# A change to a kernel

A Trainium2 kernel in Tile for eight cores. Each change is traced through the code before it is run; then its result is given, and at the end why.

## The inputs

From the reference program:

~~~python
kernel_name = 'mk_seq_preln_d1_jaxref_r8_ea6a46'
_drawn_inputs = setup_float32
def setup_float32(seed: int=0):
    np.random.seed(seed)
    _w = jnp.asarray
    def _L0_attn_setup():
        import jax, jax.numpy as jnp
        import numpy as np
        NQ, NKV, HD, SW = (32, 8, 64, 64)
        QM = NQ // NKV
        def _rope_tables(L):
            inv_freq = (1.0 / 1024.0) ** jnp.linspace(0.0, 1.0, HD // 4)
            inv_freq = jnp.concatenate([inv_freq, jnp.zeros(HD // 4)])
            theta = jnp.arange(L, dtype=jnp.float32)[:, None] * inv_freq[None, :]
            return (jnp.cos(theta), jnp.sin(theta))
        def _apply_rope(x, cos, sin):
            x1, x2 = jnp.split(x, 2, axis=-1)
            return jnp.concatenate([x1 * cos + x2 * sin, -x1 * sin + x2 * cos], axis=-1)
        key = jax.random.key(0)
        k1, k2, k3 = jax.random.split(key, 3)
        B, L, D = (1, 256, 256)
        x = jax.random.normal(k1, (B, L, D), jnp.float32)
        W_qkv = jax.random.normal(k2, (D, (NQ + 2 * NKV) * HD), jnp.float32) * 0.02
        W_out = jax.random.normal(k3, (NQ * HD, D), jnp.float32) * 0.02
        s = jnp.zeros((1, NKV, QM), jnp.float32)
        return {'x': x, 'W_qkv': W_qkv, 'W_out': W_out, 's': s}
    _L0_attn_in = _L0_attn_setup()
    def _L0_ffn_setup():
        import math
        import jax, jax.numpy as jnp
        import numpy as np
        NUM_EXPERTS = 8
        TOP_K = 2
        CAP_FACTOR = 1.25
        D_MODEL = 256
        D_HIDDEN = 1024
        B, S = (4, 256)
        key = jax.random.key(0)
        ks = jax.random.split(key, 6)
        x = jax.random.normal(ks[0], (B, S, D_MODEL), dtype=jnp.float32)
        gating_w = jax.random.normal(ks[1], (D_MODEL, NUM_EXPERTS), dtype=jnp.float32) * (1.0 / math.sqrt(D_MODEL))
        w1 = jax.random.normal(ks[2], (NUM_EXPERTS, D_MODEL, D_HIDDEN), dtype=jnp.float32) * (1.0 / math.sqrt(D_MODEL))
        b1 = jnp.zeros((NUM_EXPERTS, D_HIDDEN), dtype=jnp.float32)
        w2 = jax.random.normal(ks[3], (NUM_EXPERTS, D_HIDDEN, D_MODEL), dtype=jnp.float32) * (1.0 / math.sqrt(D_HIDDEN))
        b2 = jnp.zeros((NUM_EXPERTS, D_MODEL), dtype=jnp.float32)
        return {'x': x, 'gating_w': gating_w, 'w1': w1, 'b1': b1, 'w2': w2, 'b2': b2}
    _L0_ffn_in = _L0_ffn_setup()
    _d = {'L0_attn_x': _L0_attn_in['x'], 'L0_attn_W_qkv': _L0_attn_in['W_qkv'], 'L0_attn_W_out': _L0_attn_in['W_out'], 'L0_attn_s': _L0_attn_in['s'], 'L0_ffn_gating_w': _L0_ffn_in['gating_w'], 'L0_ffn_w1': _L0_ffn_in['w1'], 'L0_ffn_b1': _L0_ffn_in['b1'], 'L0_ffn_w2': _L0_ffn_in['w2'], 'L0_ffn_b2': _L0_ffn_in['b2']}
    _x0 = _d['L0_attn_x']
    _d['L0_attn_x'] = jax.random.normal(jax.random.fold_in(jax.random.key(0), 1), (4, 512, 256), dtype=_x0.dtype)
    del _x0
    return _d
def setup_float32(seed=0):
    import zlib
    import numpy as np
    out = dict(_drawn_inputs(seed))
    spreads = {'L0_attn_s': (0.0, 0.1), 'L0_ffn_b1': (0.0, 0.1), 'L0_ffn_b2': (0.0, 0.1)}
    factors = {}
    for name, (base, spread) in spreads.items():
        noise = np.random.default_rng([zlib.crc32(name.encode()), seed]).standard_normal(out[name].shape)
        drawn = base * np.exp(spread * noise) if base else spread * noise
        out[name] = jnp.asarray(drawn.astype(out[name].dtype))
    for name, factor in factors.items():
        out[name] = (out[name] * factor).astype(out[name].dtype)
    return out
def setup_inputs():
    return {k: jnp.asarray(v).astype(jnp.bfloat16) for k, v in setup_float32(0).items()}
~~~

## The kernel

This version passes the check below. Parts that the changes do not touch are left out, as marked.

~~~python
from contextlib import ExitStack
import numpy as np
import ml_dtypes
import concourse.tile as tile
import concourse.bass as bass
from concourse import mybir
from concourse.libnrt import PhysicalAddress, get_dma_mask_from_physical, logical_to_physical_core_id
F32 = mybir.dt.float32
BF16 = mybir.dt.bfloat16
I32 = mybir.dt.int32
U32 = mybir.dt.uint32
ALU = mybir.AluOpType
ACT = mybir.ActivationFunctionType
AX = mybir.AxisListType
GROUPS = [list(range(8))]
S = 96
SU = 16
SI = S // SU
CAP = 640.0
H = SI // 2
def input_shard_spec():
    return {"L0_attn_x": (("core_a", "core_b"), "hbm", None)}
def _shared_consts():
    p = np.arange(128)
    ident = np.eye(128)
    tri = (p[:, None] < p[None, :]).astype(np.float64)
    ones = np.ones((128, 128))
    trim = tri - 256.0 * ident
    i8 = np.broadcast_to(np.arange(8), (128, 8))
    q = np.arange(256)
    m0 = 1.0 - ((q[None, :] >= p[:, None]) & (q[None, :] < p[:, None] + 64))
    iota = np.broadcast_to(np.repeat(np.arange(S) - 256.0, 8), (128, S * 8))
    return np.concatenate([ident, trim, ones, m0, i8, iota], axis=1).astype(ml_dtypes.bfloat16)
def _core_consts():
# ... lines 35 to 43 left out
        mask = np.ones((128, 64), np.float32)
# ... lines 45 to 50 left out
    return out
def bc(ap, dim, n):
    a = ap.unsqueeze(dim)
    shape = list(a.shape)
    shape[dim] = n
    return a.to_broadcast(shape)
def kernel(tc: tile.TileContext, ins: dict, outs: list) -> None:
# ... lines 58 to 63 left out
    V, A, G, PE = nc.vector, nc.scalar, nc.gpsimd, nc.tensor
    sconst = nc.inline_tensor(_shared_consts(), name="sconst")
    cconst = nc.inline_tensor(_core_consts(), name="cconst")
    with ExitStack() as es:
        const = es.enter_context(tc.tile_pool(name="const", bufs=1))
        big = es.enter_context(tc.tile_pool(name="big", bufs=1))
        work = es.enter_context(tc.tile_pool(name="work", bufs=2))
        small = es.enter_context(tc.tile_pool(name="small", bufs=2))
        PS = bass.MemoryType.PSUM
        ps_o = es.enter_context(tc.tile_pool(name="ps_o", bufs=2, space=PS))
        ps_m = es.enter_context(tc.tile_pool(name="ps_m", bufs=2, space=PS))
        scores = es.enter_context(ExitStack())
        ps_s = scores.enter_context(tc.tile_pool(name="ps_s", bufs=2, space=PS))
        A.preload_act_table_set("natural_log_exp_and_others")
        xt = big.tile([128, 2, 256], BF16, name="xt")
        nc.sync.dma_start(out=xt[:], in_=x_flat.rearrange("(t p) d -> p t d", p=128))
        cst = const.tile([128, 648], BF16, name="cst")
        nc.scalar.dma_start(out=cst[:], in_=sconst[:, 0:648])
        ident, trim, ones, m0 = (cst[:, 0:128], cst[:, 128:256], cst[:, 256:384], cst[:, 384:640])
        i8 = cst[:, 640:648]
        wq = big.tile([128, 2, 3072], BF16, name="wq")
# ... lines 85 to 88 left out
        cc_t = const.tile([128, 200], F32, name="cc_t")
# ... lines 90 to 92 left out
        wo = big.tile([128, 16, 256], BF16, name="wo")
        sink = const.tile([128, 32], BF16, name="sink")
        nc.scalar.dma_start(out=sink[:], in_=s_in.rearrange("o g m -> (o g m)").unsqueeze(0).to_broadcast([128, 32]))
        gwb = const.tile([128, 2, 8], BF16, name="gwb")
        nc.scalar.dma_start(out=gwb[:], in_=gw.rearrange("(k p) e -> p k e", p=128))
        w1s = big.tile([128, 2, 1024], BF16, name="w1s")
        w2s = big.tile([128, 8, 256], BF16, name="w2s")
        b1b = const.tile([128, 8], BF16, name="b1b")
        b2b = const.tile([128, 256], BF16, name="b2b")
        iota = const.tile([128, S * 8], BF16, name="iota")
        def late_loads():
            for t in (wo[:, 0, 0:1], w1s[:, 0, 0:1], w2s[:, 0, 0:1], iota[:, 0:1], b1b[:, 0:1], b2b[:, 0:1]):
                G.tensor_copy(t, vf[:, 0, 0, 0:1])
            nc.sync.dma_start(out=wo[:], in_=wout.rearrange("(b p) n -> p b n", p=128))
            nc.sync.dma_start(out=iota[:], in_=sconst[:, 648:648 + S * 8])
            nc.sync.dma_start(out=w1s[:], in_=w1[bass.ds(pid, 1), :, :].rearrange("o (k p) h -> p (o k) h", p=128))
            nc.sync.dma_start(out=w2s[:], in_=w2[bass.ds(pid, 1), :, :].rearrange("o (k p) h -> p (o k) h", p=128))
            nc.sync.dma_start(out=b1b[:], in_=b1[bass.ds(pid, 1), :].rearrange("o (k p) -> p (o k)", p=128))
            nc.sync.dma_start(out=b2b[:], in_=b2[bass.ds(pid, 1), :].to_broadcast([128, 256]))
            G.tensor_copy(b1f[:], b1b[:])
        epsc = const.tile([128, 1], F32, name="epsc")
        G.memset(epsc[:], 1e-5)
        warm = const.tile([128, 512], BF16, name="warm")
        G.memset(warm[:], 0.0)
        def rstd_of(mv, n, name, r=None):
            if r is None:
                r = small.tile([128, n], F32, name="rs" + name)
            ln = small.tile([128, n], F32, name="ln" + name)
            A.activation(ln[:], mv[:, :, 1], ACT.Ln, bias=epsc[:])
            A.activation(r[:], ln[:], ACT.Exp, scale=-0.5)
            return r
        def stats(src, mv):
            st = small.tile([128, 6], F32, name="bnst", bufs=4)
            V.bn_stats(st[:], src)
            V.bn_aggr(mv, st[:])
        qTa = big.tile([128, 4, 4, 256], BF16, name="qTa")
        qT = [qTa[:, j, :, :] for j in range(4)]
        kTo, kTf = (big.tile([128, 4, 256], BF16, name="kT" + n) for n in "of")
        vo, vf = (big.tile([128, 2, 8, 65], BF16, name="v" + n) for n in "of")
        aT = big.tile([128, 16, 256], BF16, name="aT")
        xnT = big.tile([128, 2, 256], BF16, name="xnT")
        G.memset(vo[:, :, :, 64:65], 1.0)
        def k_tile(kt):
            return (kTo, kTf)[kt // 2][:, :, (kt % 2) * 128:(kt % 2 + 1) * 128]
        def v_tile(kt):
            return (vo, vf)[kt // 2][:, kt % 2, :, :]
        den_all = big.tile([128, 8, 2, 4], F32, name="den_all")
        esink = const.tile([128, 32], F32, name="esink")
        m3 = const.tile([128, 64], BF16, name="m3")
        cs_v = cc_t[:, 0:128].rearrange("p (t c f j) -> p t c f j", t=2, c=2, f=2)
        def ln_tiles(ts, name):
            mv = small.tile([128, len(ts), 2], F32, name="mv" + name)
            for i, t in enumerate(ts):
                stats(xt[:, t, :], mv[:, i, :])
            r = rstd_of(mv, len(ts), name)
            xn = [work.tile([128, 256], BF16, name="xn") for t in ts]
            for i, t in enumerate(ts):
                V.tensor_scalar(xn[i][:], xt[:, t, :], mv[:, i, 0:1], r[:, i:i + 1], ALU.subtract, ALU.mult)
            return xn
        def ln_transpose(xn):
            for t in range(2):
                pt = ps_m.tile([128, 2, 128], BF16, name="pt", tag="m")
                for k in range(2):
                    PE.transpose(pt[:, k, :], xn[t][:, k * 128:(k + 1) * 128], ident)
                (A.copy if t == 0 else V.tensor_copy)(xnT[:, :, t * 128:(t + 1) * 128], pt[:])
        def project(pp, t, w):
            for k in range(2):
                PE.matmul(pp, lhsT=xnT[:, k, t * 128:(t + 1) * 128], rhs=w(k), start=(k == 0), stop=(k == 1))
        def q_cols(j, mp):
            return lambda k: wq[:, k, j * 512:(j + 1) * 512].rearrange("p (g m d) -> p m g d", g=2, m=4)[:, 2 * mp:2 * mp + 2, :, :]
        def rope(pp, nh, name, pass_eng, evac=None):
            r = work.tile([128, 2, nh * 64], BF16, name="r" + name)
            t1 = work.tile([128, 2, nh, 2, 16], BF16, name="t1" + name)
            t2 = work.tile([128, 2, nh, 2, 16], BF16, name="t2" + name)
            view = lambda ap: ap.rearrange("p t (h f r j) -> p t h f r j", h=nh, f=2, r=2, j=16)
            v16 = lambda ap: ap.rearrange("p t (g r j) -> p t g r j", r=2, j=16)
            if evac is not None:
                evac(r[:], pp)
                src = r[:]
            else:
                src = pp
            v, rv = view(src), view(r[:])
            cs, sn = cs_v[:, :, 0, :, :], cs_v[:, :, 1, :, :]
            V.tensor_tensor(t1[:], v[:, :, :, :, 0, :], bc(cs, 2, nh), ALU.mult)
            for f in range(2):
                V.tensor_tensor(t2[:, :, :, f, :], v[:, :, :, 1 - f, 0, :], bc(sn[:, :, f, :], 2, nh), ALU.mult)
            if evac is None:
                for pe_, ts in pass_eng:
                    pe_(v16(r[:])[:, ts, :, 1, :], v16(src)[:, ts, :, 1, :])
            V.tensor_tensor(rv[:, :, :, :, 0, :], t1[:], t2[:], ALU.add)
            return r
        def each_t(f):
            return [(f, 0), (f, 1)]
        def both_t(f):
            return [(f, slice(0, 2))]
        def heads_T(pt, r, nb):
            for b in range(nb):
                for t in range(2):
                    PE.transpose(pt[:, b, t, :], r[:, t, b * 128:(b + 1) * 128], ident)
        def do_v(t, copy):
            pp = ps_o.tile([128, 512], F32, name="pv", tag="o")
            project(pp[:], t, lambda k: wq[:, k, 2560:3072])
            copy(vo[:, t, :, 0:64], pp[:].rearrange("p (h d) -> p h d", h=8))
        def q_proj(j, mp, pass_eng):
            pp = ps_m.tile([128, 2, 256], F32, name="pp", tag="m")
            for t in range(2):
                project(pp[:, t, :], t, q_cols(j, mp))
            return rope(pp[:], 4, "q", pass_eng)
        def q_trans(j, mp, r):
            pt = ps_m.tile([128, 2, 2, 128], BF16, name="ptq", tag="m")
            heads_T(pt, r, 2)
            V.tensor_copy(qTa[:, j, 2 * mp:2 * mp + 2, :], pt[:].rearrange("p m t c -> p m (t c)"))
        def score(j, mp, kt, eng=None):
            sc = ps_s.tile([128, 2, 2, 256], F32, name="sc", tag="sc")
            for g in range(2):
                PE.matmul(sc[:, g, :, :], lhsT=k_tile(kt)[g * 64:(g + 1) * 64, j, :],
                          rhs=qT[j][g * 64:(g + 1) * 64, 2 * mp:2 * mp + 2, :], start=True, stop=True)
            pe = work.tile([128, 4, 256], BF16, name="pe%d" % kt)
            A.activation(pe[:], sc[:].rearrange("p a b q -> p (a b) q"), ACT.Exp, scale=0.125)
            if kt == 0:
                (eng or G).tensor_tensor(pe[:, :, 0:192], pe[:, :, 0:192], bc(m0[:, 0:192], 1, 4), ALU.mult)
            elif kt == 1:
                (eng or G).tensor_tensor(pe[:, :, 128:256], pe[:, :, 128:256], bc(m0[:, 0:128], 1, 4), ALU.mult)
            elif kt == 3:
                (eng or G).tensor_tensor(pe[:, :, 0:64], pe[:, :, 0:64], bc(m3[:], 1, 4), ALU.mult)
            return pe
        acc = big.tile([128, 2, 256], F32, name="acc")
        class Av:
            def __init__(self, n, j, mp, P):
                self.n, self.j, self.mp, self.P, self.at = n, j, mp, P, [None, None]
            def av(self, qt):
                j, mp, P = self.j, self.mp, self.P
                o = ps_o.tile([128, 4, 65], F32, name="o", tag="o")
                for g in range(2):
                    for mm in range(2):
                        for kt in range(4):
                            PE.matmul(o[:, g * 2 + mm, :], lhsT=P[kt][:, g * 2 + mm, qt * 128:(qt + 1) * 128],
                                      rhs=v_tile(kt)[:, 2 * j + g, :], start=(kt == 0), stop=(kt == 3))
                den = den_all[:, self.n, qt, :]
                es_v = esink[:].rearrange("p (j g m) -> p j g m", j=4, g=2)[:, j, :, 2 * mp:2 * mp + 2]
                V.tensor_tensor(den.rearrange("p (g m) -> p g m", g=2),
                                o[:, :, 64].rearrange("p (g m) -> p g m", g=2), es_v, ALU.add)
                rd = small.tile([128, 4], F32, name="rd")
                V.reciprocal(rd[:], den)
                self.at[qt] = at = work.tile([128, 4, 64], BF16, name="at", bufs=4)
                V.tensor_tensor(at[:], o[:, :, 0:64], bc(rd[:], 2, 64), ALU.mult)
            def tr(self, qts=(0, 1), copy=None):
                n = len(qts)
                pa = ps_m.tile([128, 2, n, 128], BF16, name="pa", tag="m")
                for i, qt in enumerate(qts):
                    for g in range(2):
                        PE.transpose(pa[:, g, i, :], self.at[qt][:, 2 * g:2 * g + 2, :].rearrange("p a d -> p (a d)"), ident)
                dst = aT[:].rearrange("p (j g m) q -> p j g m q", j=4, g=2)[:, self.j, :, self.mp, qts[0] * 128:(qts[-1] + 1) * 128]
                (copy or V.tensor_copy)(dst, pa[:].rearrange("p g q c -> p g (q c)"))
        def outproj(blocks, first, qts=(0, 1)):
            y = ps_m.tile([128, 2, 256], F32, name="y", tag="m")
            for qt in qts:
                for i, b in enumerate(blocks):
                    PE.matmul(y[:, qt, :], lhsT=aT[:, b, qt * 128:(qt + 1) * 128], rhs=wo[:, b, :],
                              start=(i == 0), stop=(i == len(blocks) - 1))
            q0, q1 = qts[0], qts[-1] + 1
            V.tensor_tensor(acc[:, q0:q1, :], y[:, q0:q1, :], xt[:, q0:q1, :] if first else acc[:, q0:q1, :], ALU.add)
        its = [(j, mp) for j in range(4) for mp in range(2)]
        blk = lambda j, mp: [4 * j + mp, 4 * j + 2 + mp]
        identf = const.tile([128, 128], F32, name="identf")
        G.tensor_copy(identf[:], ident)
        gwf = const.tile([128, 2, 8], F32, name="gwf")
        G.tensor_copy(gwf[:], gwb[:])
        i8f = const.tile([128, 8], F32, name="i8f")
        G.tensor_copy(i8f[:], i8)
        onesf = const.tile([128, 128], F32, name="onesf")
        G.memset(onesf[:], 1.0 / 256.0)
        b1f = const.tile([128, 8], F32, name="b1f")
        gc = const.tile([128, 2, 8], F32, name="gc")
        gc2 = const.tile([128, 2, 2, 8], BF16, name="gc2")
        woT = big.tile([128, 2, 8, 128], BF16, name="woT")
        wg = big.tile([128, 8, 2, 8], BF16, name="wg")
        wgf = big.tile([128, 8, 8], F32, name="wgf")
        def gate_centre():
            pg = ps_m.tile([128, 8], F32, name="pg", tag="m")
            for k in range(2):
                PE.matmul(pg[:], lhsT=onesf[:], rhs=gwf[:, k, :], start=(k == 0), stop=(k == 1))
            V.tensor_tensor(gc[:], gwf[:], bc(pg[:], 1, 2), ALU.subtract)
            V.tensor_copy(gc2[:, :, 0, :], gc[:])
            V.tensor_tensor(gc2[:, :, 1, :], gc[:], gc2[:, :, 0, :], ALU.subtract)
        def wo_transpose(h):
            pw_ = ps_m.tile([128, 2, 4, 128], BF16, name="pw_", tag="m")
            for i in range(4):
                for k in range(2):
                    PE.transpose(pw_[:, k, i, :], wo[:, 8 + 4 * h + i, k * 128:(k + 1) * 128], ident)
            V.tensor_copy(woT[:, :, 4 * h:4 * h + 4, :], pw_[:])
        def gate_wo():
            pwg = ps_o.tile([128, 8, 2, 8], F32, name="pwg", tag="o")
            for i in range(8):
                for k in range(2):
                    PE.matmul(pwg[:, i, :, :], lhsT=woT[:, k, i, :], rhs=gc2[:, k, :, :], start=(k == 0), stop=(k == 1))
            V.tensor_copy(wgf[:], pwg[:, :, 1, :])
            V.tensor_tensor(wgf[:], pwg[:, :, 0, :], wgf[:], ALU.add)
            V.tensor_copy(wg[:, :, 0, :], wgf[:])
            V.tensor_tensor(wg[:, :, 1, :], wgf[:], wg[:, :, 0, :], ALU.subtract)
        x2 = acc
        ahl = big.tile([128, 2, 2, 256], BF16, name="ahl")
        x2T = big.tile([128, 2, 256], F32, name="x2T")
        lgp = big.tile([128, 2, 8], F32, name="lgp")
        lg = big.tile([128, 2, 8], F32, name="lg")
        mx = big.tile([128, 2, 8], F32, name="mx")
        mv2 = big.tile([128, 2, 2], F32, name="mv2")
        rstd2 = big.tile([128, 2], F32, name="rstd2")
        M = big.tile([128, 2, 8], BF16, name="M")
        nb = big.tile([128, 2, 256], BF16, name="nb")
        poss = big.tile([128, 2, 8], BF16, name="poss")
        D = [big.tile([128, SI, SU, 8], BF16, name="D%d" % t) for t in range(2)]
        cnt = big.tile([128, 8], F32, name="cnt")
        send = [big.tile([128, 2, 8, S // 2], BF16, name="send%d" % h) for h in range(2)]
        ok = big.tile([128, 64], BF16, name="ok")
        okl = big.tile([128, 64], BF16, name="okl")
        fl = big.tile([128, 1], I32, name="fl")
        def x2_transpose(t):
            pn = ps_m.tile([128, 2, 128], F32, name="pn", tag="m")
            for k in range(2):
                PE.transpose(pn[:, k, :], x2[:, t, k * 128:(k + 1) * 128], identf[:])
            V.tensor_copy(x2T[:, :, t * 128:(t + 1) * 128], pn[:])
        def x2_logits(dst, t):
            pl = ps_m.tile([128, 8], F32, name="pl", tag="m")
            for k in range(2):
                PE.matmul(pl[:], lhsT=x2T[:, k, t * 128:(t + 1) * 128], rhs=gc[:, k, :], start=(k == 0), stop=(k == 1))
            V.tensor_copy(dst[:, t, :], pl[:])
        def norm2(t):
            V.tensor_scalar(nb[:, t, :], x2[:, t, :], mv2[:, t, 0:1], rstd2[:, t:t + 1], ALU.subtract, ALU.mult)
        def slots(flagged):
            pos = ps_o.tile([128, 2, 8], F32, name="pos", tag="o")
# ... lines 324 to 327 left out
            pc = ps_o.tile([128, 72], F32, name="pc", tag="o")
            for t in range(2):
                PE.matmul(pc[:, 0:8], lhsT=ones, rhs=M[:, t, :], start=(t == 0), stop=(t == 1))
            if flagged:
                PE.matmul(pc[:, 8:72], lhsT=ones, rhs=ok[:], start=True, stop=True)
                with nc.allow_low_precision("a sum of small whole numbers"):
                    V.tensor_reduce(fl[:], pc[:], AX.X, ALU.add)
            A.copy(cnt[:], pc[:, 0:8])
        def build_D(t):
            iov = iota[:].rearrange("p (i u e) -> p i u e", u=SU, e=8)
            V.tensor_tensor(D[t][:], iov, bc(bc(poss[:, t, :], 1, SU), 1, SI), ALU.is_equal)
        allr = [[big.tile([128, 4, 256], BF16, name="allr%d_%d" % (f, t)) for t in range(2)] for f in range(2)]
        def warm_up(n, pool=ps_s, tag="sc"):
            pw = pool.tile([128, 512], F32, name="pw", tag=tag)
            for i in range(n):
                PE.matmul(pw[:], lhsT=warm[:, 0:128], rhs=warm[:], start=True, stop=True)
        def hop(src, dst):
            ps, pd = (logical_to_physical_core_id(c, node, trn_type="TRN2") for c in (src, dst))
            return get_dma_mask_from_physical(ps, pd), PhysicalAddress.from_phys(pd)
        def exchange():
            nonlocal node
            pieces = [(kTo[:, 0, :], kTf[:, 0, :]), (vo[:], vf[:]), (kTo[:, 1:4, :], kTf[:, 1:4, :])]
            with tc.collective(replica_groups=GROUPS, shared_outs=[d for _, d in pieces], sems=4) as cc:
                passed = cc.remote_sem_update_broadcast(cc.sems[3]).ins
                for arm in tc.SwitchCoreId([mybir.EngineType.Pool]):
                    node = arm.node_id_4 & 1
                    me = arm.logical % 8
                    other = arm.logical - me + (me ^ 1)
                    mask, pa = hop(arm.logical, other)
                    for i, (src, dst) in enumerate(pieces):
                        cc.remote_dma(dst, src, remote_sem=cc.sems[i], pid=pa.pnc, routing_id=pa.rid, dma_engine_mask=mask)
                    for i, (src, dst) in enumerate(pieces):
                        cc.wait_inc(cc.sems[i], bin(mask).count("1"), acquire=[dst])
                cc.wait_inc(cc.sems[3], passed.remote_sem_inc(), acquire=[vf[:]])
        node = 0
        with tc.manual_schedule(engines={mybir.EngineType.PE}):
            warm_up(6)
            xa = ln_tiles((0, 1), "a")
            ln_transpose(xa)
            pk0 = ps_m.tile([128, 2, 128], F32, name="pk0", tag="m")
            for t in range(2):
                project(pk0[:, t, :], t, lambda k: wq[:, k, 2048:2176])
            rk0 = rope(pk0[:], 2, "k0", both_t(V.tensor_copy))
            pp0 = ps_m.tile([128, 2, 256], F32, name="pp", tag="m")
            for t in range(2):
                project(pp0[:, t, :], t, q_cols(0, 0))
            rq = rope(pp0[:], 4, "q", None, evac=A.copy)
            pp1 = ps_s.tile([128, 2, 2, 256], F32, name="pp1", tag="sc")
            for t in range(2):
                project(pp1[:, 0, t, :], t, q_cols(0, 1))
            do_v(0, A.copy)
            pkr = ps_s.tile([128, 2, 512], F32, name="pkr", tag="sc")
            for t in range(2):
                project(pkr[:, t, 0:384], t, lambda k: wq[:, k, 2176:2560])
            do_v(1, A.copy)
            ptk = ps_m.tile([128, 2, 128], BF16, name="ptk", tag="m")
            heads_T(ptk[:].unsqueeze(1), rk0, 1)
            V.tensor_copy(kTo[:, 0, :], ptk[:].rearrange("p t c -> p (t c)"))
            q_trans(0, 0, rq)
            G.tensor_copy(m3[:], cc_t[:, 128:192])
            A.activation(esink[:], sink[:], ACT.Exp)
            rq = rope(pp1[:, 0, :, :], 4, "q", None, evac=A.copy)
            rkr = rope(pkr[:, :, 0:384], 6, "kr", None, evac=A.copy)
            avs = []
            pend_q = None
            for n, (j, mp) in enumerate(its):
                P = [None] * 4
                for idx, kt in enumerate((0, 1, 2, 3) if n == 0 else (3, 0, 1, 2)):
                    P[kt] = score(j, mp, kt, eng=V if n in (0, 7) else None)
                    if n == 0:
                        if idx == 0:
                            q_trans(0, 1, rq)
                            ptr = ps_o.tile([128, 3, 2, 128], BF16, name="ptr", tag="o")
                            heads_T(ptr, rkr, 3)
                            V.tensor_copy(kTo[:, 1:4, :], ptr[:].rearrange("p j t c -> p j (t c)"))
                        elif idx == 1:
                            exchange()
                            late_loads()
                    if idx == 0 and 0 < n < 7:
                        pend_q = q_proj(*its[n + 1], both_t(V.tensor_copy))
                    if idx == 0:
                        if n >= 2:
                            avs[n - 2].tr()
                        if n == 7:
                            for a in allr[0] + allr[1]:
                                G.tensor_copy(a[:, 0, 0:1], P[kt][:, 0, 0:1])
                                G.memset(a[:], 0.0)
                            x2_transpose(0)
                            x2_transpose(1)
                    if idx == 1:
                        if n:
                            avs[n - 1].av(0)
                    elif idx == 2:
                        if n:
                            avs[n - 1].av(1)
                        if 0 < n < 7:
                            q_trans(*its[n + 1], pend_q)
                        if n == 7:
# ... lines 426 to 428 left out
                            V.tensor_tensor(ahl[:, 1, :, :], acc[:], ahl[:, 0, :, :], ALU.subtract)
                    elif idx == 3:
                        if n == 1:
                            gate_centre()
# ... lines 433 to 437 left out
                        if n in (3, 4, 5, 6):
                            jj = (n - 3) // 2
                            outproj(blk(jj, 0) + blk(jj, 1), first=(jj == 0), qts=((n - 3) % 2,))
                avs.append(Av(n, j, mp, P))
            y3 = ps_s.tile([128, 2, 512], F32, name="y3", tag="sc")
            def y3_add(t, blocks, start=False, stop=False):
                for i, b in enumerate(blocks):
                    PE.matmul(y3[:, t, 0:256], lhsT=aT[:, b, t * 128:(t + 1) * 128], rhs=wo[:, b, :],
                              start=start and i == 0, stop=stop and i == len(blocks) - 1)
            for t in range(2):
                y3_add(t, range(8, 12), start=True)
            avs[6].tr()
        dv = den_all[:].rearrange("p n q m -> p (n q m)")
        with tc.manual_schedule(engines={mybir.EngineType.PE, mybir.EngineType.DVE, mybir.EngineType.Activation}):
            last = avs[7]
            last.av(0)
            last.av(1)
            G.tensor_scalar(okl[:], dv, 1e-20, -1.0, ALU.is_ge, ALU.mult)
            G.tensor_scalar(ok[:], dv, 1e25, None, ALU.is_le)
            G.tensor_tensor(ok[:], ok[:], okl[:], ALU.mult)
            plw = ps_s.tile([128, 2, 512], F32, name="plw", tag="sc")
            def logits_add(t, blocks, start=False, stop=False):
                for i, b in enumerate(blocks):
                    for hl in range(2):
                        PE.matmul(plw[:, t, 0:8], lhsT=aT[:, b, t * 128:(t + 1) * 128], rhs=wg[:, b - 8, hl, :],
                                  start=start and i == 0 and hl == 0, stop=stop and i == len(blocks) - 1 and hl == 1)
# ... lines 464 to 481 left out
            sts = [small.tile([128, 6], F32, name="bnst", bufs=4) for t in range(2)]
# ... lines 483 to 490 left out
            nmr = small.tile([128, 1], F32, name="nmr")
# ... lines 492 to 498 left out
        with tc.If(safe > 512 - 8192), tc.tile_pool(name="fb", bufs=1) as fb:
            neg = [fb.tile([128, 512], F32, name="neg%d" % t) for t in range(2)]
            m3p = fb.tile([128, 128], BF16, name="m3p")
# ... lines 502 to 505 left out
            for t, kt, src in ((0, 0, m0[:, 0:128]), (1, 0, m0[:, 128:256]), (1, 1, m0[:, 0:128]), (0, 3, m3p[:])):
                pm = ps_m.tile([128, 128], BF16, name="pm", tag="m")
# ... lines 508 to 511 left out
            kc = fb.tile([128, 512], BF16, name="kc")
            vc = fb.tile([128, 4, 2, 64], BF16, name="vc")
            sj = fb.tile([128, 2, 4], F32, name="sj")
            qj = fb.tile([128, 4, 256], BF16, name="qj")
            woj = fb.tile([128, 4, 256], BF16, name="woj")
            atj = fb.tile([128, 2, 2, 4, 64], BF16, name="atj")
            aTj = fb.tile([128, 4, 256], BF16, name="aTj")
            qc = fb.tile([128, 256], BF16, name="qc")
            one = lambda ap: ap.rearrange("p o c -> p (o c)")
            with tc.For_i(0, 4, 1) as j:
# ... lines 522 to 529 left out
                with tc.For_i(0, 4, 1) as m:
                    A.copy(qc[:], one(qj[:, bass.ds(m, 1), :]))
                    for qt in range(2):
                        for g in range(2):
                            sp = ps_s.tile([128, 512], F32, name="sp", tag="sc")
                            PE.matmul(sp[:], lhsT=qc[g * 64:(g + 1) * 64, qt * 128:(qt + 1) * 128],
                                      rhs=kc[g * 64:(g + 1) * 64, :], start=True, stop=True)
                            sm = fb.tile([128, 512], F32, name="sm", bufs=2)
                            V.tensor_tensor(sm[:], sp[:], neg[qt][:], ALU.add)
                            ng = fb.tile([128, 1], F32, name="ng", bufs=2)
# ... lines 540 to 543 left out
                            pf_ = fb.tile([128, 512], BF16, name="pf_", bufs=2)
                            dn_ = fb.tile([128, 2], F32, name="dn_", bufs=2)
                            A.activation(pf_[:], sm[:], ACT.Exp, bias=ng[:], scale=0.125, accum_out=dn_[:, 0:1])
                            A.activation(dn_[:, 1:2], sh, ACT.Exp, bias=ng[:])
                            rf_ = fb.tile([128, 1], F32, name="rf_", bufs=2)
                            V.tensor_tensor(rf_[:], dn_[:, 0:1], dn_[:, 1:2], ALU.add)
                            V.reciprocal(rf_[:], rf_[:])
                            pp_ = ps_m.tile([128, 4, 128], BF16, name="pp_", tag="m")
                            for kt in range(4):
                                PE.transpose(pp_[:, kt, :], pf_[:, kt * 128:(kt + 1) * 128], ident)
                            pT = fb.tile([128, 4, 128], BF16, name="pT", bufs=2)
                            V.tensor_copy(pT[:], pp_[:])
                            of = ps_o.tile([128, 64], F32, name="of", tag="o")
# ... lines 557 to 559 left out
                paj = ps_m.tile([128, 4, 2, 128], BF16, name="paj", tag="m")
# ... lines 561 to 564 left out
                yj = ps_m.tile([128, 2, 256], F32, name="yj", tag="m")
                for t in range(2):
                    for b in range(4):
                        PE.matmul(yj[:, t, :], lhsT=aTj[:, b, t * 128:(t + 1) * 128], rhs=woj[:, b, :], start=(b == 0), stop=(b == 3))
                V.tensor_tensor(acc[:], acc[:], yj[:], ALU.add)
            ix = fb.tile([128, 2, 8], U32, name="ix")
            ixf = fb.tile([128, 2, 8], F32, name="ixf")
            o1 = fb.tile([128, 2, 8], F32, name="o1")
            o2 = fb.tile([128, 2, 8], F32, name="o2")
# ... lines 574 to 579 left out
            V.tensor_copy(ixf[:], ix[:])
            V.tensor_tensor(o1[:], bc(i8f[:], 1, 2), bc(ixf[:, :, 0], 2, 8), ALU.is_equal)
            V.tensor_tensor(o2[:], bc(i8f[:], 1, 2), bc(ixf[:, :, 1], 2, 8), ALU.is_equal)
            V.tensor_tensor(M[:], o1[:], o2[:], ALU.add)
            slots(False)
            rstd_of(mv2, 2, "d", rstd2)
# ... lines 586 to 589 left out
        ps_f = es.enter_context(tc.tile_pool(name="ps_f", bufs=4, space=PS))
        E3 = {mybir.EngineType.PE, mybir.EngineType.DVE, mybir.EngineType.Activation}
        with tc.manual_schedule(engines=E3):
            pbs = [[ps_f.tile([128, 512], F32, name="pb", tag="f") for dt in range(2)] for h in range(2)]
            def pb_mm(t, h, dt):
                PE.matmul(pbs[h][dt][:, 0:H * 128], lhsT=nb[:, t, dt * 128:(dt + 1) * 128],
                          rhs=D[t][:, h * H:(h + 1) * H, :, :].rearrange("p i u e -> p (i u e)"),
                          start=(t == 0), stop=(t == 1))
# ... lines 598 to 600 left out
            for h in range(2):
                for dt in range(2):
                    pb_mm(1, h, dt)
                    (V.tensor_copy if dt == 0 else A.copy)(
                        send[h][:, dt, :, :].rearrange("p e (i u) -> p e i u", u=SU),
                        pbs[h][dt][:, 0:H * 128].rearrange("p (i u e) -> p e i u", i=H, e=8))
            warm_up(8, ps_f, "f")
        recv = [big.tile([128, 2, 8, S // 2], BF16, name="recv%d" % h) for h in range(2)]
        rcnt = big.tile([128, 8, 8], F32, name="rcnt")
        with tc.collective(replica_groups=GROUPS, shared_outs=[recv[0][:], recv[1][:], rcnt[:]], sems=3) as cc:
            i1 = cc.remote_dma_broadcast_einops(rcnt[:], cnt[:], remote_sem=cc.sems[2], repeat="R p f -> S p R f")
            i0 = [cc.remote_dma_broadcast_einops(recv[d][:], send[d][:], remote_sem=cc.sems[d],
                                                 rearrange="R P d S F -> S P d R F") for d in range(2)]
            cc.wait_inc(cc.sems[2], i1, acquire=[rcnt[:]])
            for d in range(2):
                cc.wait_inc(cc.sems[d], i0[d], acquire=[recv[d][:]])
        ngm = big.tile([128, 2], F32, name="ngm")
        V.scalar_tensor_tensor(ngm[:], mx[:, :, 0], -1.0, rstd2[:], ALU.mult, ALU.mult)
        ex = big.tile([128, 2, 8], F32, name="ex")
        z = big.tile([128, 2], F32, name="z")
        for t in range(2):
            A.activation(ex[:, t, :], lg[:, t, :], ACT.Exp, bias=ngm[:, t:t + 1], scale=rstd2[:, t:t + 1], accum_out=z[:, t:t + 1])
        V.tensor_tensor(ex[:], ex[:], M[:], ALU.mult)
        dn = big.tile([128, 2], F32, name="dn")
# ... lines 625 to 627 left out
        Wt = big.tile([128, 2, 8], F32, name="Wt")
        V.tensor_tensor(Wt[:], ex[:], bc(dn[:], 2, 8), ALU.mult)
        prior = big.tile([128, 8, 8], F32, name="prior")
        V.tensor_tensor(prior[:], rcnt[:], bc(cc_t[:, 192:200], 2, 8), ALU.mult)
        base = big.tile([128, 8], F32, name="base")
        V.tensor_reduce(base[:], prior[:].rearrange("p r e -> p e r"), AX.X, ALU.add)
        gp = big.tile([128, 2, 8], F32, name="gp")
        V.tensor_tensor(gp[:], poss[:], bc(base[:], 1, 2), ALU.add)
        wv = big.tile([128, 2, 8], BF16, name="wv")
        V.scalar_tensor_tensor(wv[:], gp[:], CAP - 256.0, Wt[:], ALU.is_lt, ALU.mult)
        wx = big.tile([128, 2, 8], F32, name="wx")
        V.scalar_tensor_tensor(wx[:], poss[:], S - 256.0, wv[:], ALU.is_ge, ALU.mult)
        wxn = big.tile([128, 16], BF16, name="wxn")
        V.tensor_scalar(wxn[:], wx[:].rearrange("p t e -> p (t e)"), 0.0, None, ALU.is_gt)
        pk = ps_m.tile([128, 16], F32, name="pk", tag="m")
        PE.matmul(pk[:], lhsT=ones, rhs=wxn[:], start=True, stop=True)
        flo = big.tile([128, 1], I32, name="flo")
# ... lines 645 to 648 left out
        C = big.tile([128, SI, 256], BF16, name="C")
        hT = [[big.tile([128, H, 8, SU], BF16, name="hT%d_%d" % (h, k)) for k in range(8)] for h in range(2)]
        ysend = [big.tile([128, H, 256], BF16, name="ysend%d" % h) for h in range(2)]
        Dw = []
        for t in range(2):
            dw = work.tile([128, SI, 8, SU], BF16, name="Dw")
            G.tensor_tensor(dw[:], D[t][:].rearrange("p i u e -> p i e u"), bc(bc(wv[:, t, :], 1, SI), 3, SU), ALU.mult)
            Dw.append(dw)
        def c_transpose(t, h):
            pcm = ps_m.tile([128, H, 128], BF16, name="pcm", tag="m")
            for i in range(H):
                PE.transpose(pcm[:, i, :], Dw[t][:, h * H + i, :, :].rearrange("p e u -> p (e u)"), ident)
            V.tensor_copy(C[:, h * H:(h + 1) * H, t * 128:(t + 1) * 128], pcm[:])
        with tc.manual_schedule(engines=E3):
            for h in range(2):
                for hk in range(8):
                    ph = ps_f.tile([128, 512], F32, name="ph", tag="f")
# ... lines 666 to 675 left out
                for i in range(H):
                    py = ps_o.tile([128, 256], F32, name="py", tag="o")
# ... lines 678 to 681 left out
        with tc.If(over > 0, preferred_fallthrough_block=False), tc.tile_pool(name="ob", bufs=1) as ob:
            nbT = ob.tile([128, 2, 256], BF16, name="nbT")
            for t in range(2):
                for k in range(2):
                    pt_ = ps_m.tile([128, 128], BF16, name="pt_", tag="m")
                    PE.transpose(pt_[:], nb[:, t, k * 128:(k + 1) * 128], ident)
                    V.tensor_copy(nbT[:, k, t * 128:(t + 1) * 128], pt_[:])
            with tc.For_i(0, 8, 1) as e:
                w1e = ob.tile([128, 2, 1024], BF16, name="w1e")
                nc.sync.dma_start(out=w1e[:], in_=w1[bass.ds(e, 1), :, :].rearrange("o (k p) h -> p (o k) h", p=128))
                w2e = ob.tile([128, 8, 256], BF16, name="w2e")
                nc.sync.dma_start(out=w2e[:], in_=w2[bass.ds(e, 1), :, :].rearrange("o (k p) h -> p (o k) h", p=128))
                b1e = ob.tile([128, 8], BF16, name="b1e")
                nc.sync.dma_start(out=b1e[:], in_=b1[bass.ds(e, 1), :].rearrange("o (k p) -> p (o k)", p=128))
                b2e = ob.tile([128, 256], BF16, name="b2e")
                nc.sync.dma_start(out=b2e[:], in_=b2[bass.ds(e, 1), :].to_broadcast([128, 256]))
                b1ef = ob.tile([128, 8], F32, name="b1ef")
                V.tensor_copy(b1ef[:], b1e[:])
                he = ob.tile([128, 8, 256], BF16, name="he")
                for hk in range(8):
                    pe_ = ps_f.tile([128, 256], F32, name="pe_", tag="f")
# ... lines 703 to 706 left out
                for t in range(2):
                    po_ = ps_o.tile([128, 256], F32, name="po_", tag="o")
# ... lines 709 to 711 left out
                    ye = ob.tile([128, 256], F32, name="ye")
                    V.tensor_tensor(ye[:], po_[:], b2e[:], ALU.add)
                    V.scalar_tensor_tensor(x2[:, t, :], ye[:], wx[:, t, bass.ds(e, 1)], x2[:, t, :], ALU.mult, ALU.add)
        yrecv = [big.tile([128, H, 256], BF16, name="yrecv%d" % h) for h in range(2)]
        with tc.collective(replica_groups=GROUPS, shared_outs=[yrecv[0][:], yrecv[1][:]], sems=2) as cc:
            i0 = [cc.remote_dma_broadcast_einops(yrecv[h][:], ysend[h][:], remote_sem=cc.sems[h],
                                                 rearrange="R (S u) i f -> S (R u) i f", sizes={"u": SU}) for h in range(2)]
            for h in range(2):
                cc.wait_inc(cc.sems[h], i0[h], acquire=[yrecv[h][:]])
        fin = [big.tile([128, 256], BF16, name="fin%d" % t) for t in range(2)]
        with tc.manual_schedule(engines=E3):
            pf = [ps_m.tile([128, 256], F32, name="pf", tag="m") for t in range(2)]
# ... lines 724 to 731 left out
        pieces = [(0, 0), (0, 1), (1, 0), (1, 1)]
        with tc.collective(replica_groups=GROUPS, shared_outs=[allr[f][t][:] for f, t in pieces], sems=4) as cc:
            for arm in tc.SwitchCoreId([mybir.EngineType.Pool]):
# ... lines 735 to 741 left out
                if me == 0:
                    for f, t in pieces:
                        total = sum(bin(hop(root + 4 * f + r, root)[0]).count("1") for r in range(4))
                        cc.wait_inc(cc.sems[f * 2 + t], total, acquire=[allr[f][t][:]])
        for i, (f, t) in enumerate(pieces):
            (nc.sync if i % 2 == 0 else nc.scalar).dma_start(out=ov[f, t], in_=allr[f][t][:])
~~~

## The check

Each version is built for the chip and then run in the instruction-level simulator with its race detector on. The run must end, and the outputs must be finite and agree with the reference within bounds. A version can fail by a data race, a semaphore race, a deadlock, NaN or inf, wrong values, a read of memory that it has not written, or a refusal by the build. The simulator fills memory that was never written with NaN and refuses most reads of bytes that still belong to an earlier tile. Tile gives a tile its slot at its first write; tiles of one tag take their slots in the order in which the code first writes them, while other ready work may be reordered; a deadlock over slots is found when the kernel is built. The race detector takes semaphore waits and drains, with what follows from them, as order. Queue order serves between TensorE's matmuls and transposes, except in the row-tile case below; on another engine it does not order a compute instruction's write after an earlier compute instruction's read, whatever the distance. It also counts as data races, when nothing orders them, two engines on one PSUM bank and 32-partition quadrant, reads included; two matmuls from different row tiles of one tiling mode into one bank and quadrant; and two Pool instructions in which different Q7 cores both read or both write the same 16 partitions, the cores being counted from each operand's start partition. A wait on an engine's compute instruction covers its earlier compute instructions. Most reads of SBUF or PSUM bytes last written under another tensor's name are refused, padding included.

## Change 1, to the kernel above

~~~diff
--- before.py
+++ after.py
@@ -160,7 +160,7 @@
                 PE.matmul(pp, lhsT=xnT[:, k, t * 128:(t + 1) * 128], rhs=w(k), start=(k == 0), stop=(k == 1))
         def q_cols(j, mp):
             return lambda k: wq[:, k, j * 512:(j + 1) * 512].rearrange("p (g m d) -> p m g d", g=2, m=4)[:, 2 * mp:2 * mp + 2, :, :]
-        def rope(pp, nh, name, pass_eng, evac=None):
+        def rope(pp, nh, name, evac=None, eng=V):
             r = work.tile([128, 2, nh * 64], BF16, name="r" + name)
             t1 = work.tile([128, 2, nh, 2, 16], BF16, name="t1" + name)
             t2 = work.tile([128, 2, nh, 2, 16], BF16, name="t2" + name)
@@ -168,23 +168,18 @@
             v16 = lambda ap: ap.rearrange("p t (g r j) -> p t g r j", r=2, j=16)
             if evac is not None:
                 evac(r[:], pp)
-                src = r[:]
-            else:
-                src = pp
-            v, rv = view(src), view(r[:])
-            cs, sn = cs_v[:, :, 0, :, :], cs_v[:, :, 1, :, :]
-            V.tensor_tensor(t1[:], v[:, :, :, :, 0, :], bc(cs, 2, nh), ALU.mult)
-            for f in range(2):
-                V.tensor_tensor(t2[:, :, :, f, :], v[:, :, :, 1 - f, 0, :], bc(sn[:, :, f, :], 2, nh), ALU.mult)
-            if evac is None:
-                for pe_, ts in pass_eng:
-                    pe_(v16(r[:])[:, ts, :, 1, :], v16(src)[:, ts, :, 1, :])
-            V.tensor_tensor(rv[:, :, :, :, 0, :], t1[:], t2[:], ALU.add)
-            return r
-        def each_t(f):
-            return [(f, 0), (f, 1)]
-        def both_t(f):
-            return [(f, slice(0, 2))]
+            def rotate():
+                src = pp if evac is None else r[:]
+                v, rv = view(src), view(r[:])
+                cs, sn = cs_v[:, :, 0, :, :], cs_v[:, :, 1, :, :]
+                eng.tensor_tensor(t1[:], v[:, :, :, :, 0, :], bc(cs, 2, nh), ALU.mult)
+                for f in range(2):
+                    eng.tensor_tensor(t2[:, :, :, f, :], v[:, :, :, 1 - f, 0, :], bc(sn[:, :, f, :], 2, nh), ALU.mult)
+                if evac is None:
+                    eng.tensor_copy(v16(r[:])[:, :, :, 1, :], v16(src)[:, :, :, 1, :])
+                eng.tensor_tensor(rv[:, :, :, :, 0, :], t1[:], t2[:], ALU.add)
+                return r
+            return rotate
         def heads_T(pt, r, nb):
             for b in range(nb):
                 for t in range(2):
@@ -193,29 +188,30 @@
             pp = ps_o.tile([128, 512], F32, name="pv", tag="o")
             project(pp[:], t, lambda k: wq[:, k, 2560:3072])
             copy(vo[:, t, :, 0:64], pp[:].rearrange("p (h d) -> p h d", h=8))
-        def q_proj(j, mp, pass_eng):
+        def q_proj(j, mp):
             pp = ps_m.tile([128, 2, 256], F32, name="pp", tag="m")
             for t in range(2):
                 project(pp[:, t, :], t, q_cols(j, mp))
-            return rope(pp[:], 4, "q", pass_eng)
+            return rope(pp[:], 4, "q")
         def q_trans(j, mp, r):
             pt = ps_m.tile([128, 2, 2, 128], BF16, name="ptq", tag="m")
             heads_T(pt, r, 2)
             V.tensor_copy(qTa[:, j, 2 * mp:2 * mp + 2, :], pt[:].rearrange("p m t c -> p m (t c)"))
-        def score(j, mp, kt, eng=None):
+        def score(j, mp, kt):
             sc = ps_s.tile([128, 2, 2, 256], F32, name="sc", tag="sc")
             for g in range(2):
                 PE.matmul(sc[:, g, :, :], lhsT=k_tile(kt)[g * 64:(g + 1) * 64, j, :],
                           rhs=qT[j][g * 64:(g + 1) * 64, 2 * mp:2 * mp + 2, :], start=True, stop=True)
             pe = work.tile([128, 4, 256], BF16, name="pe%d" % kt)
             A.activation(pe[:], sc[:].rearrange("p a b q -> p (a b) q"), ACT.Exp, scale=0.125)
+            return pe
+        def mask(pe, kt, eng=G):
             if kt == 0:
-                (eng or G).tensor_tensor(pe[:, :, 0:192], pe[:, :, 0:192], bc(m0[:, 0:192], 1, 4), ALU.mult)
+                eng.tensor_tensor(pe[:, :, 0:192], pe[:, :, 0:192], bc(m0[:, 0:192], 1, 4), ALU.mult)
             elif kt == 1:
-                (eng or G).tensor_tensor(pe[:, :, 128:256], pe[:, :, 128:256], bc(m0[:, 0:128], 1, 4), ALU.mult)
+                eng.tensor_tensor(pe[:, :, 128:256], pe[:, :, 128:256], bc(m0[:, 0:128], 1, 4), ALU.mult)
             elif kt == 3:
-                (eng or G).tensor_tensor(pe[:, :, 0:64], pe[:, :, 0:64], bc(m3[:], 1, 4), ALU.mult)
-            return pe
+                eng.tensor_tensor(pe[:, :, 0:64], pe[:, :, 0:64], bc(m3[:], 1, 4), ALU.mult)
         acc = big.tile([128, 2, 256], F32, name="acc")
         class Av:
             def __init__(self, n, j, mp, P):
@@ -344,11 +340,10 @@
         def hop(src, dst):
             ps, pd = (logical_to_physical_core_id(c, node, trn_type="TRN2") for c in (src, dst))
             return get_dma_mask_from_physical(ps, pd), PhysicalAddress.from_phys(pd)
-        def exchange():
+        def exchange(pieces):
             nonlocal node
-            pieces = [(kTo[:, 0, :], kTf[:, 0, :]), (vo[:], vf[:]), (kTo[:, 1:4, :], kTf[:, 1:4, :])]
-            with tc.collective(replica_groups=GROUPS, shared_outs=[d for _, d in pieces], sems=4) as cc:
-                passed = cc.remote_sem_update_broadcast(cc.sems[3]).ins
+            with tc.collective(replica_groups=GROUPS, shared_outs=[d for _, d in pieces], sems=len(pieces) + 1) as cc:
+                passed = cc.remote_sem_update_broadcast(cc.sems[-1]).ins
                 for arm in tc.SwitchCoreId([mybir.EngineType.Pool]):
                     node = arm.node_id_4 & 1
                     me = arm.logical % 8
@@ -358,53 +353,64 @@
                         cc.remote_dma(dst, src, remote_sem=cc.sems[i], pid=pa.pnc, routing_id=pa.rid, dma_engine_mask=mask)
                     for i, (src, dst) in enumerate(pieces):
                         cc.wait_inc(cc.sems[i], bin(mask).count("1"), acquire=[dst])
-                cc.wait_inc(cc.sems[3], passed.remote_sem_inc(), acquire=[vf[:]])
+                cc.wait_inc(cc.sems[-1], passed.remote_sem_inc(), acquire=[pieces[-1][1]])
         node = 0
-        with tc.manual_schedule(engines={mybir.EngineType.PE}):
+        E3 = {mybir.EngineType.PE, mybir.EngineType.DVE, mybir.EngineType.Activation}
+        avs = []
+        with tc.manual_schedule(engines=E3):
             warm_up(6)
             xa = ln_tiles((0, 1), "a")
+            A.activation(esink[:], sink[:], ACT.Exp)
             ln_transpose(xa)
             pk0 = ps_m.tile([128, 2, 128], F32, name="pk0", tag="m")
             for t in range(2):
                 project(pk0[:, t, :], t, lambda k: wq[:, k, 2048:2176])
-            rk0 = rope(pk0[:], 2, "k0", both_t(V.tensor_copy))
-            pp0 = ps_m.tile([128, 2, 256], F32, name="pp", tag="m")
-            for t in range(2):
-                project(pp0[:, t, :], t, q_cols(0, 0))
-            rq = rope(pp0[:], 4, "q", None, evac=A.copy)
+            rk0 = rope(pk0[:], 2, "k0", A.copy, G)()
+            rq = q_proj(0, 0)()
             pp1 = ps_s.tile([128, 2, 2, 256], F32, name="pp1", tag="sc")
             for t in range(2):
                 project(pp1[:, 0, t, :], t, q_cols(0, 1))
+            rot_q1 = rope(pp1[:, 0, :, :], 4, "q", A.copy)
             do_v(0, A.copy)
-            pkr = ps_s.tile([128, 2, 512], F32, name="pkr", tag="sc")
-            for t in range(2):
-                project(pkr[:, t, 0:384], t, lambda k: wq[:, k, 2176:2560])
-            do_v(1, A.copy)
             ptk = ps_m.tile([128, 2, 128], BF16, name="ptk", tag="m")
             heads_T(ptk[:].unsqueeze(1), rk0, 1)
             V.tensor_copy(kTo[:, 0, :], ptk[:].rearrange("p t c -> p (t c)"))
+            do_v(1, A.copy)
             q_trans(0, 0, rq)
+            pkr = ps_s.tile([128, 2, 512], F32, name="pkr", tag="sc")
+            for t in range(2):
+                project(pkr[:, t, 0:384], t, lambda k: wq[:, k, 2176:2560])
+            rot_kr = rope(pkr[:, :, 0:384], 6, "kr", A.copy)
             G.tensor_copy(m3[:], cc_t[:, 128:192])
-            A.activation(esink[:], sink[:], ACT.Exp)
-            rq = rope(pp1[:, 0, :, :], 4, "q", None, evac=A.copy)
-            rkr = rope(pkr[:, :, 0:384], 6, "kr", None, evac=A.copy)
-            avs = []
-            pend_q = None
-            for n, (j, mp) in enumerate(its):
+            rq = rot_q1()
+            P = [None] * 4
+            P[0] = score(0, 0, 0)
+            q_trans(0, 1, rq)
+            P[1] = score(0, 0, 1)
+            rkr = rot_kr()
+            rot_q = q_proj(*its[2])
+            exchange([(kTo[:, 0, :], kTf[:, 0, :]), (vo[:], vf[:])])
+            P[2] = score(0, 0, 2)
+            ptr = ps_o.tile([128, 3, 2, 128], BF16, name="ptr", tag="o")
+            heads_T(ptr, rkr, 3)
+            V.tensor_copy(kTo[:, 1:4, :], ptr[:].rearrange("p j t c -> p j (t c)"))
+            exchange([(kTo[:, 1:4, :], kTf[:, 1:4, :])])
+            late_loads()
+            rq = rot_q()
+            mask(P[0], 0, V)
+            P[3] = score(0, 0, 3)
+            mask(P[1], 1, V)
+            mask(P[3], 3, V)
+            avs.append(Av(0, 0, 0, P))
+        with tc.manual_schedule(engines={mybir.EngineType.PE}):
+            for n, (j, mp) in list(enumerate(its))[1:]:
                 P = [None] * 4
-                for idx, kt in enumerate((0, 1, 2, 3) if n == 0 else (3, 0, 1, 2)):
-                    P[kt] = score(j, mp, kt, eng=V if n in (0, 7) else None)
-                    if n == 0:
-                        if idx == 0:
-                            q_trans(0, 1, rq)
-                            ptr = ps_o.tile([128, 3, 2, 128], BF16, name="ptr", tag="o")
-                            heads_T(ptr, rkr, 3)
-                            V.tensor_copy(kTo[:, 1:4, :], ptr[:].rearrange("p j t c -> p j (t c)"))
-                        elif idx == 1:
-                            exchange()
-                            late_loads()
-                    if idx == 0 and 0 < n < 7:
-                        pend_q = q_proj(*its[n + 1], both_t(V.tensor_copy))
+                for idx, kt in enumerate((3, 0, 1, 2)):
+                    P[kt] = score(j, mp, kt)
+                    mask(P[kt], kt, V if n == 7 else G)
+                    if idx == 0 and n < 6:
+                        rot_q = q_proj(*its[n + 2])
+                        rq_next = rot_q()
                     if idx == 0:
                         if n >= 2:
                             avs[n - 2].tr()
@@ -415,13 +421,12 @@
                             x2_transpose(0)
                             x2_transpose(1)
                     if idx == 1:
-                        if n:
-                            avs[n - 1].av(0)
+                        avs[n - 1].av(0)
                     elif idx == 2:
-                        if n:
-                            avs[n - 1].av(1)
-                        if 0 < n < 7:
-                            q_trans(*its[n + 1], pend_q)
+                        avs[n - 1].av(1)
+                        if n < 7:
+                            q_trans(*its[n + 1], rq)
+                            rq = rq_next
                         if n == 7:
                             x2_logits(lgp, 0)
                             x2_logits(lgp, 1)
@@ -588,7 +593,6 @@
                 norm2(t)
         scores.close()
         ps_f = es.enter_context(tc.tile_pool(name="ps_f", bufs=4, space=PS))
-        E3 = {mybir.EngineType.PE, mybir.EngineType.DVE, mybir.EngineType.Activation}
         with tc.manual_schedule(engines=E3):
             pbs = [[ps_f.tile([128, 512], F32, name="pb", tag="f") for dt in range(2)] for h in range(2)]
             def pb_mm(t, h, dt):
~~~

### Trace

1. Hunks in order.
   - `rope`: the rotation becomes a closure with a chosen engine. Tags `r*`, `t1*`, `t2*` in `work` (2 slots). `each_t` and `both_t` go.
   - `q_proj` returns the closure; `score` loses its mask; `mask` is new (`pe0`, `pe1`, `pe3`, `m0`, `m3`).
   - `exchange(pieces)`: `len(pieces) + 1` semaphores, the last for `passed`.
   - The prologue and n = 0 are unrolled under PE, DVE and Activation order. Tags `m`, `o`, `sc`. There are two exchanges, of kTo/kTf block 0 with vo/vf, then blocks 1:4.
   - The loop starts at n = 1, with q projection two iterations ahead.
   - `E3` moves up, with the same value.

2. Names. `eng=V` and `eng=G` are bound before the `def`s. `E3` and `avs` stay in the kernel's scope. `mask, pa = hop(...)` inside `exchange` binds a local, so the function `mask` survives. `b1f` exists before `late_loads()` runs. The printed lines have no remaining call of `both_t` or of `score(..., eng=...)`.

3. Does the new Pool rotation touch PSUM? `rk0 = rope(pk0[:], 2, "k0", A.copy, G)()` has `evac`, so `A.copy` moves pk0 into `r` and `src = pp if evac is None else r[:]` picks SBUF. Pool then works on `r`, `t1`, `t2` and `cc_t`, all SBUF, which suits the Trainium skill's rule in "PSUM — Partial Sum Buffer" that GpSimd cannot reach PSUM. The shapes with nh = 2 are those Vector had: `cs` as t, a zero step over h, and merged (f, j). Every operand starts at partition 0, so each Q7 core keeps its own 16 partitions. The final add overwrites part of `r` that both products read; they are tracked tile accesses, so Tile places the waits.

4. The direct path. `rq = q_proj(0, 0)()` has no `evac`: Vector multiplies pp (PSUM) by `cs` (SBUF), which is one PSUM input. The pass-through `eng.tensor_copy(v16(r[:])[:, :, :, 1, :], ...)` covers both t. Together with the add, all of `r` is written before `heads_T` reads it.

5. Slots of `m` (2), by first write: pt0 slot 0, pt1 slot 1, pk0 slot 0 (freed by A's copy of pt0), pp(0,0) slot 1 (freed by V's copy of pt1), ptk slot 0 (freed by A's evacuation of pk0), ptq(0,0) slot 1 (freed by V's rotation), ptq(0,1) slot 0 (freed by V's copy of ptk), pp(its[2]) slot 1 (freed by V's copy of ptq(0,0)). Then n = 1: pp(its[3]) slot 0, freed by V's copy of ptq(0,1); ptq(its[2]) needs slot 1, freed by `rq = rot_q()`. No other `m` tile is first written while pp(its[2]) waits for its rotation. Each release precedes its need in code order.

6. Slots of `sc`: pw 0, pp1 1, pkr 0, score0 1, score1 0, score2 1, score3 0. score0 needs pp1's release. Could the delayed `rot_q1()` hold it? The evacuation runs inside `rope`, not in the closure, and the closure then reads `r`; pp1 is free after A's copy. The same holds for pkr before score1. Slots of `o`: pv0 0, pv1 1, ptr 0 after A's copy of pv0. These close.

7. `rq` slots (2): (0,0) is first written by V, (0,1) by A's evacuation, its[2] by `rot_q()`, its[3] in n = 1. its[2] takes the slot of (0,0), released by `q_trans(0, 0, rq)`. its[3] takes that of (0,1), released by `q_trans(0, 1, rq)`. `t1q` and `t2q` are written only in rotations, in that same order.

8. Is there a cycle among the fixed orders?
   - A: Ln, Exp, esink, pt0, pk0, pp1, v0, v1, pkr, Exp 0 to 3.
   - V: norms, pt1, rotate (0,0), ptk, ptq(0,0), rotate (0,1), ptq(0,1), rotate kr, ptr copy, rotate its[2], masks 0, 1, 3.
   - PE: xn transposes, pk0, (0,0), pp1, v0, ptk, v1, ptq(0,0), pkr, score0, ptq(0,1), score1, its[2], score2, ptr, score3.
   ptk on PE waits for Pool's rotation, which among these three orders waits only for A's copy of pk0. V reaches the ptk copy after rotate (0,0), whose matmuls precede ptk. score0 waits for V's two copies, both before V's rotate (0,1). Exp 0 follows all evacuations on A. Every edge points back to work already placed.

9. The two exchanges across cores. The first sends `kTo[:, 0, :]` and `vo`; both are complete from ptk, v0, v1 and the early memset of column 64. score2 reads `kTf[:, 0, 0:128]`, acquired by the first exchange. PE does ptr after score2, so the second exchange on every core follows the first. Does the first ever need something of the second? No: `kTo[:, 1:4, :]` is absent from its pieces. score3 reads `kTf[:, 0, 128:256]`, again from the first. Heads j = 1 to 3 of kTf are first read at n = 2, after the second.

10. Semaphores. With two pieces, sems 0 and 1 serve the DMAs and `cc.sems[-1]` is 2; with one piece, 0 and 1. Index i never meets the last. Each remote DMA raises its own semaphore by the count that `bin(mask).count("1")` waits for, and `passed.remote_sem_inc()` matches the broadcast. A fast core could be in the second exchange while its peer is still in the first: may its increments meet the peer's earlier waits? Both exchanges carry the all-core `passed` broadcast, waited on at the end of each. The wait's `acquire` is vf in the first and `kTf[:, 1:4, :]` in the second. Nothing in the data ties the second exchange's start to the wait on vf. What holds it is Pool's order around the `SwitchCoreId` block and the collective's own ready signals, which the printed lines do not show. The Trainium skill does not say how those signals are allotted. This stays a risk without a shown failure.

11. `late_loads()` still copies from vf, which the first exchange acquires, so its writes and DMAs follow that exchange. wo is first read in the loop. The copies may share time with the second exchange, but their bytes are not its bytes.

12. Masks of n = 0. `mask(P[0], 0, V)`, `mask(P[1], 1, V)` and `mask(P[3], 3, V)` come before `avs.append(Av(0, 0, 0, P))`; the first reader is `avs[0].av(0)` at n = 1, idx 1. kt = 2 has no mask, as in the older `score`. m3 is written by Pool before. `work` has two slots per `pe%d`; n = 2 reuses those of n = 0 after `avs[0].av(1)` at n = 1.

13. Loop indices. n = 1: rq is its[2]; `q_proj(*its[3])` yields rq_next; `q_trans(*its[2], rq)`; rq becomes its[3]. n = 3: projects its[5], transposes its[4]. n = 5: projects its[7], transposes its[6]. n = 6: no projection, `q_trans(*its[7], rq)` uses its[7]; the leftover rq_next is unused after. n = 7: neither. At n = 1 the scores use its[1], transposed in the prologue. All eight heads are covered once.

14. esink moves earlier on A. It needs only the sink load, issued before, and Exp is in the preloaded set. `m3` and `esink` keep one writer each.

15. Weighing. No read precedes its writer, slots and fixed orders close, and indices cover each head once. `_core_consts` and `slots` are partly left out and untouched. The riskiest new access is the second remote exchange, close behind the first; `cc.wait_inc(cc.sems[-1], passed.remote_sem_inc(), acquire=[pieces[-1][1]])` at the end of each speaks for it. A semaphore race there is the only possible fault left. The forecast is a pass.

Verdict before the run: it passes the check (chance of passing: 77 in 100).

### Result

The version passed the check.

## Why change 1 passed

A near version read memory that it had not written, or went out of bounds:

~~~text
concourse.bass_interp.WorkerFailure: Worker process crashed during simulation: 1 (exit code 1), 2 (exit code 1), 3 (exit code 1), 4 (exit code 1), 5 (exit code 1), 6 (exit code 1), 7 (exit code 1), 8 (exit code 1)
Worker 1 raised RuntimeError: Attempt to read data for sbuf tensor kTf_146 (id: 22) accessed memory that's uninitialized
(The other workers' errors are in this exception's `raised`, and on stderr.)
~~~

From that version to this one:

~~~diff
--- before.py
+++ after.py
@@ -341,9 +341,8 @@
             ps, pd = (logical_to_physical_core_id(c, node, trn_type="TRN2") for c in (src, dst))
             return get_dma_mask_from_physical(ps, pd), PhysicalAddress.from_phys(pd)
-        def exchange():
+        def exchange(pieces):
             nonlocal node
-            pieces = [(kTo[:, 0, :], kTf[:, 0, :]), (vo[:], vf[:]), (kTo[:, 1:4, :], kTf[:, 1:4, :])]
-            with tc.collective(replica_groups=GROUPS, shared_outs=[d for _, d in pieces], sems=4) as cc:
-                passed = cc.remote_sem_update_broadcast(cc.sems[3]).ins
+            with tc.collective(replica_groups=GROUPS, shared_outs=[d for _, d in pieces], sems=len(pieces) + 1) as cc:
+                passed = cc.remote_sem_update_broadcast(cc.sems[-1]).ins
                 for arm in tc.SwitchCoreId([mybir.EngineType.Pool]):
                     node = arm.node_id_4 & 1
@@ -355,5 +354,5 @@
                     for i, (src, dst) in enumerate(pieces):
                         cc.wait_inc(cc.sems[i], bin(mask).count("1"), acquire=[dst])
-                cc.wait_inc(cc.sems[3], passed.remote_sem_inc(), acquire=[vf[:]])
+                cc.wait_inc(cc.sems[-1], passed.remote_sem_inc(), acquire=[pieces[-1][1]])
         node = 0
         E3 = {mybir.EngineType.PE, mybir.EngineType.DVE, mybir.EngineType.Activation}
@@ -391,9 +390,10 @@
             rkr = rot_kr()
             rot_q = q_proj(*its[2])
+            exchange([(kTo[:, 0, :], kTf[:, 0, :]), (vo[:], vf[:])])
             P[2] = score(0, 0, 2)
             ptr = ps_o.tile([128, 3, 2, 128], BF16, name="ptr", tag="o")
             heads_T(ptr, rkr, 3)
             V.tensor_copy(kTo[:, 1:4, :], ptr[:].rearrange("p j t c -> p j (t c)"))
-            exchange()
+            exchange([(kTo[:, 1:4, :], kTf[:, 1:4, :])])
             late_loads()
             rq = rot_q()
~~~

The place most easily broken is `P[2] = score(0, 0, 2)`. For kt = 2, `k_tile` gives `kTf[:, 0, 0:128]`, bytes that only the peer's DMA writes. The rule, from the message and the code: for most reads, a tile's bytes must have a writer or an acquire earlier in the code than their first read, because dependencies follow code order.

The near version called one `exchange()` after `P[2] = score(0, 0, 2)` and ptr. Its score2 matmul therefore read kTf before any traced write or acquire, and the message names `kTf_146` as uninitialized. It prints no instruction, but score2 is the only kTf read that stands before that call, and every later one follows the acquires of that call.

In this version `exchange([(kTo[:, 0, :], kTf[:, 0, :]), (vo[:], vf[:])])` precedes score2. Its `cc.wait_inc(cc.sems[i], bin(mask).count("1"), acquire=[dst])` executes nothing by default, but makes this core's later reads of `kTf[:, 0, :]` wait for the count. The source is ready: the ptk copy has written `kTo[:, 0, :]`.

Blocks 1:4 need kTo from the ptr copy, so they travel in the second call, placed after that copy. Their first reads come in the loop at j = 1, that is n = 2.

The trace in hindsight. Step 9 decided it: score2 and score3 read only `kTf[:, 0, ...]`, acquired by the first exchange, and j = 1 starts at n = 2. Step 2 rightly separates `mask, pa = hop(...)` from the function `mask`. Recounted slots of m, sc, o and rq in steps 5 to 7 hold. Step 10 is false where it says that the `passed` broadcast is waited on at the end of each exchange, and step 15 leans on the same line: by default `cc.wait_inc` executes nothing and holds no engine there; that count holds this core's later reads and writes of vf in the first exchange and of `kTf[:, 1:4, :]` in the second. Step 10 left open how the collectives' ready signals are allotted, which rests on unprinted builder behaviour; the pass settles that the detector reports no race between the two exchanges in the simulator, nothing about the chip. Its slot numbers agree with the code: sems 0, 1, 2 and then 0, 1.

To carry over. When an exchange is split or moved among unrolled reads, find for each received slice the first read in code order and check that the call acquiring that slice, with its source already written, stands before it.
